# A change to a kernel

A Trainium2 kernel in Tile. Each change is traced through the code before it is run; then its result is given, and at the end why.

## The inputs

The reference program's inputs, by name, type and shape:

~~~text
x: float32 [4, 512, 512]
ctx_2048: float32 [4, 1024, 512]
mask_BxS2_bk0: bool [4, 1024]
g_xattn: float32 [2]
g_ffn: float32 [2]
L0_ffn_router_w: float32 [8, 512]
L0_ffn_wg: float32 [8, 512, 512]
L0_ffn_wu: float32 [8, 512, 512]
L0_ffn_wd: float32 [8, 512, 512]
L1_xattn_Wq: float32 [512, 512]
L1_xattn_bq: float32 [512]
L1_xattn_Wk: float32 [512, 512]
L1_xattn_bk: float32 [512]
L1_xattn_Wv: float32 [512, 512]
L1_xattn_bv: float32 [512]
L1_xattn_Wo: float32 [512, 512]
L1_xattn_bo: float32 [512]
L1_ffn_w1: float32 [8, 512, 2048]
L1_ffn_b1: float32 [8, 2048]
L1_ffn_w2: float32 [8, 2048, 512]
L1_ffn_b2: float32 [8, 512]
~~~

## The kernel

This version passes the check below. Parts that the changes do not touch are left out, as marked.

~~~python
from contextlib import ExitStack
import concourse.bass as bass
import concourse.tile as tile
from concourse import mybir
from concourse.masks import make_identity
from concourse._compat import with_exitstack
FP = mybir.dt.float32
BF = mybir.dt.bfloat16
F8 = mybir.dt.float8e4
U8 = mybir.dt.uint8
U32 = mybir.dt.uint32
AF = mybir.ActivationFunctionType
ALU = mybir.AluOpType
AX = mybir.AxisListType
PSUM = bass.MemoryType.PSUM
P = 128
MAGIC = 12582912.0
NEG = -1.0e30
LN_EPS = 1e-5
Q_EPS = 1e-5
@with_exitstack
def flamingo_kernel(
# ... lines 23 to 47 left out
):
    nc = tc.nc
    B, S, D = x.shape
    M = mem.shape[1]
    E = wgT.shape[0]
    F = w1.shape[2]
    NT = S // P
    NK = D // P
    NM = M // P
    NF = F // P
    NH = 16
    HD = D // NH
    CAP = S // E
    HALF = 512
    def pool(stack, name, bufs=1, side=None, space=None):
        kw = {"name": name, "bufs": bufs}
        if side is not None:
            kw["side"] = side
        if space is not None:
            kw["space"] = space
        return stack.enter_context(tc.tile_pool(**kw))
    const = pool(ctx, "const")
    xpool = pool(ctx, "xres")
    ident = const.tile([P, P], FP, tag="ident", name="ident")
    make_identity(nc, ident)
    ident_bf = const.tile([P, P], BF, tag="ident_bf", name="ident_bf")
    nc.vector.tensor_copy(ident_bf, ident)
    ones = const.tile([P, P], FP, tag="ones", name="ones")
    nc.gpsimd.memset(ones, 1.0)
    magic = const.tile([P, 1], FP, tag="magic", name="magic")
    nc.gpsimd.memset(magic, MAGIC)
    iota_e = const.tile([P, E], FP, tag="iota_e", name="iota_e")
    for e in range(E):
        nc.gpsimd.memset(iota_e[:, e : e + 1], float(e))
    xs = []
    for b in range(B):
        xt = xpool.tile([P, NT, D], FP, tag=f"x{b}", name=f"x{b}")
        xs.append(xt)
    gates = const.tile([P, 4], FP, tag="gates", name="gates")
    graw = const.tile([P, 4], FP, tag="graw", name="graw")
# ... lines 88 to 92 left out
    rT = const.tile([P, NK, E], FP, tag="rT", name="rT")
    nc.gpsimd.dma_start(out=rT, in_=routerT.rearrange("(k p) e -> p k e", p=P))
    bq_t = const.tile([P, NK], FP, tag="bq", name="bq_t")
    nc.gpsimd.dma_start(out=bq_t, in_=bq)
    bk_t = const.tile([P, NK], FP, tag="bk", name="bk_t")
    nc.gpsimd.dma_start(out=bk_t, in_=bk)
    bv_t = const.tile([P, D], FP, tag="bv", name="bv_t")
    nc.gpsimd.dma_start(out=bv_t, in_=bv.to_broadcast([P, D]))
    bo_t = const.tile([P, D], FP, tag="bo", name="bo_t")
    nc.gpsimd.dma_start(out=bo_t, in_=bo.to_broadcast([P, D]))
    b1_t = const.tile([P, E, NF], FP, tag="b1", name="b1_t")
    nc.gpsimd.dma_start(out=b1_t, in_=b1)
    stat = pool(ctx, "stat", bufs=3)
    def ln_stats(b, tag):
        mv = stat.tile([P, NT, 2], FP, tag="mv", name=f"mv_{tag}_{b}")
        for j in range(NT):
            bn = stat.tile([P, 6], FP, tag="bn", name=f"bn_{tag}_{b}_{j}")
            nc.vector.bn_stats(bn, xs[b][:, j, :])
            nc.vector.bn_aggr(mv[:, j, :], bn)
        ve = stat.tile([P, NT], FP, tag="ve", name=f"ve_{tag}_{b}")
        nc.vector.tensor_scalar(ve, mv[:, :, 1], LN_EPS, None, ALU.add)
        s0 = stat.tile([P, NT], FP, tag="s0", name=f"s0_{tag}_{b}")
        nc.scalar.activation(s0, ve, AF.Sqrt)
        r0 = stat.tile([P, NT], FP, tag="r0", name=f"r0_{tag}_{b}")
        nc.vector.reciprocal(r0, s0)
        q0 = stat.tile([P, NT], FP, tag="q0", name=f"q0_{tag}_{b}")
        nc.vector.tensor_tensor(q0, ve, r0, ALU.mult)
        s1 = stat.tile([P, NT], FP, tag="s1", name=f"s1_{tag}_{b}")
        nc.vector.tensor_tensor(s1, s0, q0, ALU.add)
        s2 = stat.tile([P, NT], FP, tag="s2", name=f"s2_{tag}_{b}")
        nc.vector.tensor_scalar(s2, s1, 0.5, None, ALU.mult)
        rstd = stat.tile([P, NT], FP, tag=f"rstd{b}", name=f"rstd_{tag}_{b}", bufs=2)
        nc.vector.reciprocal(rstd, s2)
        mean = stat.tile([P, NT], FP, tag=f"mean{b}", name=f"mean_{tag}_{b}", bufs=2)
        nc.vector.tensor_copy(mean, mv[:, :, 0])
        return mean, rstd
    def normalise(dst, b, j, mean, rstd):
        nc.vector.tensor_scalar(
            dst, xs[b][:, j, :], mean[:, j : j + 1], rstd[:, j : j + 1],
            ALU.subtract, ALU.mult,
        )
    def evacuate(i, dst, src):
        if i % 2:
            nc.vector.tensor_copy(dst, src)
        else:
            nc.scalar.copy(dst, src)
    tern_stack = ctx.enter_context(ExitStack())
    ternp = pool(tern_stack, "tern", side="right")
    tern = {}
    wmean = ternp.tile([P, 3, E], FP, tag="wmean", name="wmean")
    def quantise_weight(k, e, rawp, psp):
        src = (wgT, wuT, wdT)[k]
        raw = rawp.tile([P, NK, D], FP, tag="raw", name=f"raw_{k}_{e}")
        nc.gpsimd.dma_start(out=raw, in_=src[e].rearrange("(c p) f -> p c f", p=P))
        rawf = raw.rearrange("p c f -> p (c f)")
        asum = stat.tile([P, 1], FP, tag="asum", name=f"asum_{k}_{e}")
        nc.vector.tensor_reduce(asum, rawf, AX.X, ALU.add, apply_absolute_value=True)
        tot = psp.tile([P, 512], FP, tag="tot", name=f"tot_{k}_{e}")
        nc.tensor.matmul(tot[:, 0:1], lhsT=ones, rhs=asum, start=True, stop=True)
        m = wmean[:, k, e : e + 1]
        nc.vector.tensor_scalar(m, tot[:, 0:1], 1.0 / (D * D), Q_EPS, ALU.mult, ALU.max)
        sw = stat.tile([P, 1], FP, tag="sw", name=f"sw_{k}_{e}")
        nc.vector.reciprocal(sw, m)
        nc.vector.tensor_scalar(rawf, rawf, sw, 1.0, ALU.mult, ALU.min)
        nc.vector.tensor_scalar(rawf, rawf, -1.0, MAGIC, ALU.max, ALU.add)
        t = ternp.tile([P, NK, D], F8, tag=f"t_{k}_{e}", name=f"t_{k}_{e}")
        nc.scalar.activation(
            t.rearrange("p c f -> p (c f)"), rawf, AF.Copy, bias=-MAGIC, saturate=False
        )
        tern[k, e] = t
    with ExitStack() as st:
        rawp = pool(st, "raw", bufs=2)
        memp = pool(st, "mem")
        wk = pool(st, "a_work", bufs=2)
        ps_s = pool(st, "a_ps_s", bufs=2, space=PSUM)
        ps_t = pool(st, "a_ps_t", bufs=2, space=PSUM)
        ps_o = pool(st, "a_ps_o", bufs=1, space=PSUM)
        scale0 = 1.0 / float(D) ** 0.5
        todo = [(k, e) for e in range(E) for k in range(3)]
        per_tile = -(-len(todo) // (B * NT))
        def load_batch(b):
            nc.sync.dma_start(out=xs[b], in_=x[b].rearrange("(t p) d -> p t d", p=P))
            memT_t = memp.tile([P, NK, M], FP, tag="memT", name=f"memT_{b}", bufs=2)
            nc.sync.dma_start(out=memT_t, in_=memT[b].rearrange("(k p) m -> p k m", p=P))
            mem_t = memp.tile([P, NM, D], FP, tag="mem", name=f"mem_{b}")
            nc.sync.dma_start(out=mem_t, in_=mem[b].rearrange("(c p) d -> p c d", p=P))
            mk8 = wk.tile([P, M], U8, tag="mk8", name=f"mk8_{b}")
            nc.sync.dma_start(out=mk8, in_=mask[b : b + 1, :].to_broadcast([P, M]))
            bias = wk.tile([P, M], FP, tag="mbias", name=f"mbias_{b}")
            nc.vector.tensor_scalar(bias, mk8, -1.0, -NEG / scale0, ALU.add, ALU.mult)
            valid = stat.tile([P, 1], FP, tag="valid", name=f"valid_{b}")
            nc.vector.tensor_reduce(valid, mk8, AX.X, ALU.max)
            gv = stat.tile([P, 1], FP, tag="gv", name=f"gv_{b}")
            nc.vector.tensor_tensor(gv, valid, gate_x0, ALU.mult)
            return memT_t, mem_t, bias, gv
        for b in range(B):
            memT_t, mem_t, bias, gv = load_batch(b)
            mean, rstd = ln_stats(b, "a")
            def scores(j):
                xn = wk.tile([P, D], FP, tag="xn", name=f"a_xn_{b}_{j}")
                normalise(xn, b, j, mean, rstd)
                tp = ps_t.tile([P, NK, P], FP, tag="tp", name=f"a_tp_{b}_{j}")
                for k in range(NK):
                    nc.tensor.transpose(tp[:, k, :], xn[:, bass.ts(k, P)], ident)
                xnT = wk.tile([P, NK, P], FP, tag="xnT", name=f"a_xnT_{b}_{j}")
                nc.scalar.copy(xnT, tp)
                s_ps = ps_s.tile([P, M], FP, tag="s", name=f"a_s_{b}_{j}")
                for n in range(M // HALF):
                    for k in range(NK):
                        nc.tensor.matmul(
                            s_ps[:, bass.ts(n, HALF)], lhsT=xnT[:, k, :],
                            rhs=memT_t[:, k, bass.ts(n, HALF)],
                            start=(k == 0), stop=(k == NK - 1),
                        )
                pr = wk.tile([P, M], FP, tag="pr", name=f"a_pr_{b}_{j}")
                mx = stat.tile([P, 1], FP, tag="mx", name=f"a_mx_{b}_{j}")
                nc.vector.tensor_tensor_reduce(
                    out=pr, in0=s_ps, in1=bias, scale=scale0, scalar=-3.0e38,
                    op0=ALU.add, op1=ALU.max, accum_out=mx,
                )
                nmx = stat.tile([P, 1], FP, tag="nmx", name=f"a_nmx_{b}_{j}")
                nc.vector.tensor_scalar(nmx, mx, -1.0, None, ALU.mult)
                rs = stat.tile([P, 1], FP, tag="rs", name=f"a_rs_{b}_{j}")
                nc.scalar.activation(pr, pr, AF.Exp, bias=nmx, accum_out=rs)
                rr = stat.tile([P, 1], FP, tag="rr", name=f"a_rr_{b}_{j}")
                nc.vector.reciprocal(rr, rs)
                co = stat.tile([P, 1], FP, tag="co", name=f"a_co_{b}_{j}")
                nc.vector.tensor_tensor(co, rr, gv, ALU.mult)
                return pr, co
            def readout(j, pr, co):
                prT = wk.tile([P, NM, P], FP, tag="prT", name=f"a_prT_{b}_{j}")
                for h in range(NM // 4):
                    tp = ps_t.tile([P, 4, P], FP, tag="tp", name=f"a_tp2_{b}_{j}_{h}")
                    for c in range(4):
                        nc.tensor.transpose(
                            tp[:, c, :], pr[:, bass.ts(h * 4 + c, P)], ident
                        )
                    evacuate(h, prT[:, bass.ts(h, 4), :], tp)
                o_ps = ps_o.tile([P, D], FP, tag="o", name=f"a_o_{b}_{j}")
                for c in range(NM):
                    nc.tensor.matmul(
                        o_ps, lhsT=prT[:, c, :], rhs=mem_t[:, c, :],
                        start=(c == 0), stop=(c == NM - 1),
                    )
                nc.vector.scalar_tensor_tensor(
                    xs[b][:, j, :], o_ps, co, xs[b][:, j, :], ALU.mult, ALU.add
                )
            pending = None
            for j in range(NT):
                now = (j, *scores(j))
                for _ in range(per_tile):
                    if todo:
                        quantise_weight(*todo.pop(0), rawp, ps_o)
                if pending is not None:
                    readout(*pending)
                pending = now
            readout(*pending)
    w3_stack = ctx.enter_context(ExitStack())
    w3p = pool(w3_stack, "w3")
    proj = []
    for name, w in (("q", WqT), ("k", WkT), ("v", WvT), ("o", WoT)):
        t = w3p.tile([P, NK, D], FP, tag=f"w{name}", name=f"w_{name}")
        nc.sync.dma_start(out=t, in_=w.rearrange("(k p) o -> p k o", p=P))
        proj.append(t)
    wq_t, wk_t, wv_t, wo_t = proj
    with ExitStack() as st:
        wk = pool(st, "b_work", bufs=2)
        ps_t = pool(st, "b_ps_t", bufs=2, space=PSUM)
        ps_1 = pool(st, "b_ps_1", bufs=1, space=PSUM)
        def spread(src, diag, tag, t):
            dst = wk.tile([P, NK, E, P], BF, tag=tag, name=f"{tag}_{t}")
            for i in range(NK):
                tp = ps_t.tile([P, E, P], FP, tag="tp", name=f"tp_{tag}_{t}_{i}")
                for n in range(2):
                    nc.tensor.matmul(
                        tp[:, bass.ts(n, E // 2), :], lhsT=src[:, bass.ts(i, P)],
                        rhs=diag[:, bass.ts(n, E // 2), :], start=True, stop=True,
                    )
                evacuate(i, dst[:, i], tp)
            return dst
        def up(t, mean, rstd):
            b, j = divmod(t, NT)
            xn = wk.tile([P, D], FP, tag="xn", name=f"b_xn_{t}")
            normalise(xn, b, j, mean, rstd)
            tp = ps_t.tile([P, E, P], FP, tag="tp", name=f"b_tp_{t}")
            for k in range(NK):
                nc.tensor.transpose(tp[:, k, :], xn[:, bass.ts(k, P)], ident)
            xnT = wk.tile([P, NK, P], FP, tag="xnT", name=f"b_xnT_{t}")
            nc.scalar.copy(xnT, tp[:, 0:NK, :])
            lg_ps = ps_1.tile([P, 512], FP, tag="lg", name=f"b_lgp_{t}")
            for k in range(NK):
                nc.tensor.matmul(
                    lg_ps[:, 0:E], lhsT=xnT[:, k, :], rhs=rT[:, k, :],
                    start=(k == 0), stop=(k == NK - 1),
                )
            lg = stat.tile([P, E], FP, tag="lg", name=f"b_lg_{t}")
            nc.vector.tensor_copy(lg, lg_ps[:, 0:E])
            m8 = stat.tile([P, 8], FP, tag="m8", name=f"b_m8_{t}")
            nc.vector.max(m8, lg)
            i8 = stat.tile([P, 8], U32, tag="i8", name=f"b_i8_{t}")
            nc.vector.max_index(i8, m8, lg)
            idx = stat.tile([P, 1], FP, tag="idx", name=f"b_idx_{t}")
            nc.vector.tensor_copy(idx, i8[:, 0:1])
            oh = stat.tile([P, E], FP, tag="oh", name=f"b_oh_{t}")
            nc.vector.tensor_scalar(oh, iota_e, idx, None, ALU.is_equal)
            diag = wk.tile([P, E, P], BF, tag="diag", name=f"b_diag_{t}")
            nc.gpsimd.tensor_tensor(
                diag,
                ident_bf.unsqueeze(1).to_broadcast([P, E, P]),
                oh.unsqueeze(2).to_broadcast([P, E, P]),
                ALU.mult,
            )
            ws3 = stat.tile([P, 3, E], FP, tag="ws3", name=f"b_ws3_{t}")
            nc.vector.tensor_tensor(
                ws3, wmean, oh.unsqueeze(1).to_broadcast([P, 3, E]), ALU.mult
            )
            ws = stat.tile([P, 3], FP, tag="ws", name=f"b_ws_{t}")
            nc.vector.tensor_reduce(ws, ws3, AX.X, ALU.add)
            am = stat.tile([P, 1], FP, tag="am", name=f"b_am_{t}")
            nc.vector.tensor_reduce(am, xn, AX.X, ALU.max, apply_absolute_value=True)
            amc = stat.tile([P, 1], FP, tag="amc", name=f"b_amc_{t}")
            nc.vector.tensor_scalar(amc, am, Q_EPS, None, ALU.max)
            ra = stat.tile([P, 1], FP, tag="ra", name=f"b_ra_{t}")
            nc.vector.reciprocal(ra, amc)
            sx = stat.tile([P, 1], FP, tag="sx", name=f"b_sx_{t}")
            nc.vector.tensor_scalar(sx, ra, 127.0, None, ALU.mult)
            xz = wk.tile([P, D], FP, tag="xz", name=f"b_xz_{t}")
            nc.vector.tensor_scalar(xz, xn, sx, MAGIC, ALU.mult, ALU.add)
            xi = wk.tile([P, D], BF, tag="xi", name=f"b_xi_{t}")
            nc.vector.tensor_scalar(xi, xz, -MAGIC, 127.0, ALU.add, ALU.min)
            xm = spread(xi, diag, "xm", t)
            g_ps = ps_1.tile([P, D], FP, tag="g", name=f"b_g_{t}")
            u_ps = ps_1.tile([P, D], FP, tag="u", name=f"b_u_{t}")
            for e in range(E):
                for i in range(NK):
                    first, last = e == 0 and i == 0, e == E - 1 and i == NK - 1
                    nc.tensor.matmul(
                        g_ps, lhsT=xm[:, i, e, :], rhs=tern[0, e][:, i, :],
                        start=first, stop=last,
                    )
                    nc.tensor.matmul(
                        u_ps, lhsT=xm[:, i, e, :], rhs=tern[1, e][:, i, :],
                        start=first, stop=last,
                    )
            r = wk.tile([P, D], FP, tag="r", name=f"b_r_{t}")
            nc.scalar.activation(r, g_ps, AF.Relu)
            h = wk.tile([P, D], FP, tag="h", name=f"b_h_{t}")
            nc.vector.tensor_tensor(h, u_ps, r, ALU.mult)
            nc.vector.tensor_tensor(h, h, r, ALU.mult)
            hm = stat.tile([P, 1], FP, tag="hm", name=f"b_hm_{t}")
            nc.vector.tensor_reduce(hm, h, AX.X, ALU.max, apply_absolute_value=True)
            sc2 = stat.tile([P, 2], FP, tag="sc2", name=f"b_sc2_{t}")
            nc.vector.tensor_scalar(sc2, ws[:, 0:2], amc, 1.0 / 127.0, ALU.mult, ALU.mult)
            c1 = stat.tile([P, 1], FP, tag="c1", name=f"b_c1_{t}")
            nc.vector.tensor_scalar(
                c1, sc2[:, 1:2], sc2[:, 0:1], sc2[:, 0:1], ALU.mult, ALU.mult
            )
            hc = stat.tile([P, 1], FP, tag="hc", name=f"b_hc_{t}")
            nc.vector.tensor_scalar(hc, hm, c1, Q_EPS, ALU.mult, ALU.max)
            rh = stat.tile([P, 1], FP, tag="rh", name=f"b_rh_{t}")
            nc.vector.reciprocal(rh, hc)
            kh = stat.tile([P, 1], FP, tag="kh", name=f"b_kh_{t}")
            nc.vector.tensor_scalar(kh, rh, 127.0, c1, ALU.mult, ALU.mult)
            hz = wk.tile([P, D], FP, tag="hz", name=f"b_hz_{t}")
            nc.scalar.activation(hz, h, AF.Identity, bias=magic, scale=kh)
            hi = wk.tile([P, D], BF, tag="hi", name=f"b_hi_{t}")
            nc.vector.tensor_scalar(hi, hz, -MAGIC, 127.0, ALU.add, ALU.min)
            cd = stat.tile([P, 1], FP, tag="cd", name=f"b_cd_{t}")
            nc.vector.tensor_scalar(cd, hc, 1.0 / 127.0, ws[:, 2:3], ALU.mult, ALU.mult)
            cg = stat.tile([P, 1], FP, tag="cg", name=f"b_cg_{t}")
            nc.vector.tensor_tensor(cg, cd, gate_f0, ALU.mult)
            return hi, diag, cg
        def down(t, hi, diag, cg):
            b, j = divmod(t, NT)
            hm = spread(hi, diag, "hmask", t)
            y_ps = ps_1.tile([P, D], FP, tag="y", name=f"b_y_{t}")
            for e in range(E):
                for i in range(NK):
                    nc.tensor.matmul(
                        y_ps, lhsT=hm[:, i, e, :], rhs=tern[2, e][:, i, :],
                        start=(e == 0 and i == 0), stop=(e == E - 1 and i == NK - 1),
                    )
            nc.vector.scalar_tensor_tensor(
                xs[b][:, j, :], y_ps, cg, xs[b][:, j, :], ALU.mult, ALU.add
            )
        pending = None
        for t in range(B * NT):
            if t % NT == 0:
                mean, rstd = ln_stats(t // NT, "b")
            now = (t, *up(t, mean, rstd))
            if pending is not None:
                down(*pending)
            pending = now
        down(*pending)
    tern_stack.close()
    with ExitStack() as st:
        big = pool(st, "c_big")
        wk = pool(st, "c_work", bufs=2)
        ps_s = ps_t = pool(st, "c_ps_r", bufs=7, space=PSUM)
        ps_o = pool(st, "c_ps_o", bufs=1, space=PSUM)
        scale1 = 1.0 / float(HD) ** 0.5
        ET = mybir.EngineType
        st.enter_context(
            tc.manual_schedule(engines={ET.PE, ET.Activation, ET.DVE, ET.Pool})
        )
        NG = B * NK
        U = 16
        AHEAD = 21
        LAG = 4
        ones_bf = big.tile([P, P], BF, tag="ones_bf", name="c_ones_bf")
        nc.gpsimd.memset(ones_bf, 1.0)
        pieces = []
        for i in range(2):
            t = big.tile([P, NT, 4, HD], BF, tag=f"pc{i}", name=f"c_pc_{i}")
            nc.gpsimd.memset(t, 0.0)
            pieces.append(t)
        memT_of, kT_of, qT_of, v_of, oT_of = {}, {}, {}, {}, {}
        mxn_of, mT_of, e_of, acc_of, ou_of, rec_of = {}, {}, {}, {}, {}, {}
        stats_of, xn_of, xnT_of = {}, {}, {}
        o_bank = ps_o.tile([P, S], FP, tag="o", name="c_o")
        def load_memory(b):
            t = big.tile([P, NK, M], FP, tag="memT", name=f"c_memT_{b}")
            nc.sync.dma_start(out=t, in_=memT[b].rearrange("(k p) m -> p k m", p=P))
            memT_of[b] = t
        def normalise_q(b, j):
            if j == 0:
                xnT_of[b] = [
                    big.tile([P, 2, S], FP, tag="e", name=f"c_xnT_{b}_{i}", bufs=EB)
                    for i in range(2)
                ]
            xn_of[b, j] = wk.tile([P, D], FP, tag="xn", name=f"c_xn_{b}_{j}")
            normalise(xn_of[b, j], b, j, *stats_of[b])
        def turn_q(b, j):
            xn = xn_of.pop((b, j))
            tp = ps_s.tile([P, 4, P], FP, tag="s", name=f"c_tpx_{b}_{j}")
            for k in range(NK):
                nc.tensor.transpose(tp[:, k, :], xn[:, bass.ts(k, P)], ident)
            for i in range(2):
                evacuate(i, xnT_of[b][i][:, :, bass.ts(j, P)], tp[:, 2 * i : 2 * i + 2, :])
        def project_q(b):
            xnT = xnT_of.pop(b)
            for o in range(NK):
                ps = ps_s.tile([P, 512], FP, tag="s", name=f"c_q_{b}_{o}")
# ... lines 436 to 440 left out
                qT = big.tile([P, S], FP, tag="qT", name=f"c_qT_{b}_{o}", bufs=6)
# ... lines 442 to 445 left out
        def project_k(g):
            b, o = divmod(g, NK)
            kT = big.tile([P, M], FP, tag="kT", name=f"c_kT_{g}", bufs=3)
            for n in range(M // HALF):
                ps = ps_s.tile([P, 512], FP, tag="s", name=f"c_k_{g}_{n}")
# ... lines 451 to 460 left out
        def project_v(b):
            for c in range(NM):
                v = big.tile([P, D], FP, tag=f"v{c}", name=f"c_v_{b}_{c}")
                ps = ps_s.tile([P, 512], FP, tag="s", name=f"c_vp_{b}_{c}")
                for k in range(NK):
                    nc.tensor.matmul(
                        ps, lhsT=memT_of[b][:, k, bass.ts(c, P)], rhs=wv_t[:, k, :],
                        start=(k == 0), stop=(k == NK - 1),
                    )
                nc.vector.tensor_tensor(v, ps, bv_t, ALU.add)
                v_of[b, c] = v
        def project_out(b):
            for j in range(NT):
                ps = ps_s.tile([P, 512], FP, tag="s", name=f"c_out_{b}_{j}")
# ... lines 475 to 479 left out
                y = wk.tile([P, D], FP, tag="xn", name=f"c_y_{b}_{j}")
# ... lines 481 to 484 left out
        def score_pairs(t):
# ... lines 486 to 491 left out
            if u < NG * U:
# ... lines 493 to 495 left out
                if ks == 0:
                    mxn_of[gs] = stat.tile(
# ... lines 498 to 501 left out
            for i in todo_s:
                r = slice(i * HD, (i + 1) * HD)
                s_of[i] = ps_s.tile([P, HALF], FP, tag="s", name=f"c_s_{u}_{i}")
# ... lines 505 to 508 left out
            for i in todo_t:
                r = slice(i * HD, i * HD + 3)
                t_of[i] = ps_t.tile([P, S], FP, tag="s", name=f"c_t_{t}_{i}")
# ... lines 512 to 520 left out
            if todo_t:
                e_of[t] = big.tile([P, 2, S], FP, tag="e", name=f"c_e_{t}", bufs=EB)
# ... lines 523 to 528 left out
        def split_maxima(g):
            mxn, pc = mxn_of.pop(g), pieces[g % 2]
            mm = stat.tile([P, NT, 4], FP, tag="cmm", name=f"c_mm_{g}")
            nc.vector.tensor_tensor(mm, mxn[:, 0], mxn[:, 1], ALU.max)
            nm = stat.tile([P, NT, 4], FP, tag="cnm", name=f"c_nm_{g}")
            nc.gpsimd.tensor_scalar(nm, mm, -1.0, None, ALU.mult)
            for i in range(3):
                nc.gpsimd.tensor_copy(pc[:, :, :, i], nm)
                if i < 2:
                    nc.gpsimd.tensor_tensor(nm, nm, pc[:, :, :, i], ALU.subtract)
        def turn_maxima(g):
            tp = ps_s.tile([P, NT, P], BF, tag="s", name=f"c_mtp_{g}")
            for j in range(NT):
                nc.tensor.transpose(
                    tp[:, j, :], pieces[g % 2][:, j].rearrange("p i d -> p (i d)"), ident_bf
                )
            mT = wk.tile([P, S], BF, tag="mT", name=f"c_mT_{g}")
            nc.scalar.copy(mT, tp.rearrange("p j q -> p (j q)"))
            mT_of[g] = mT
        def weigh(g, c, h):
# ... lines 549 to 557 left out
            if c == NM - 1 and h == 1:
                ou_of[g] = wk.tile([P, S], FP, tag="ou", name=f"c_ou_{g}")
                nc.scalar.copy(ou_of[g], o_bank)
        def add_chunks(t):
            g, k = divmod(t, U)
            c, p = divmod(k, 2)
            if c % 4 == 0:
                return
            if c % 4 == 1:
                acc = big.tile([P, 2, S], FP, tag="acc", name=f"c_acc_{t}", bufs=4)
                acc_of[g, c // 4, p] = acc
                nc.gpsimd.tensor_tensor(acc, e_of[t - 2], e_of[t], ALU.add)
            else:
                acc = acc_of[g, c // 4, p]
                nc.gpsimd.tensor_tensor(acc, acc, e_of[t], ALU.add)
        def sum_chunks(g, h):
            ps = ps_s.tile([P, S], FP, tag="s", name=f"c_sum_{g}_{h}")
            for i in range(4):
                nc.tensor.matmul(
                    ps[i * HD : (i + 1) * HD, :], lhsT=ones[:, 0:HD],
                    rhs=acc_of[g, h, i // 2][:, i % 2, :], start=True, stop=True,
                )
            if h == 0:
                rec_of[g] = wk.tile([P, S], FP, tag="rec", name=f"c_rec_{g}", bufs=1)
                nc.scalar.copy(rec_of[g], ps)
            else:
                nc.vector.tensor_tensor(rec_of[g], rec_of[g], ps, ALU.add)
        def divide(g, q):
            rq = rec_of[g][:, bass.ts(q, P)]
            nc.vector.reciprocal(rq, rq)
            if q == NT - 1:
                oT = big.tile([P, S], FP, tag="oT", name=f"c_oT_{g}", bufs=5)
                nc.gpsimd.tensor_tensor(oT, ou_of.pop(g), rec_of[g], ALU.mult)
                oT_of[g] = oT
        EB = 9
        LEAD = AHEAD + 2
# ... lines 594 to 640 left out
    with ExitStack() as st:
        big = pool(st, "d_big")
        wp = pool(st, "d_w", bufs=9)
        wk = pool(st, "d_work", bufs=2)
        ps_t = pool(st, "d_ps_t", bufs=2, space=PSUM)
        ps_h = pool(st, "d_ps_h", bufs=3, space=PSUM)
        ps_o = pool(st, "d_ps_o", bufs=2, space=PSUM)
        NW = 4
        FW = F // NW
        xnT = big.tile([P, NK, B, S], FP, tag="xnT", name="d_xnT")
        for b in range(B):
            mean, rstd = ln_stats(b, "d")
            for j in range(NT):
                xn = wk.tile([P, D], FP, tag="xn", name=f"d_xn_{b}_{j}")
                normalise(xn, b, j, mean, rstd)
                tp = ps_t.tile([P, NK, P], FP, tag="tp", name=f"d_tp_{b}_{j}")
# ... lines 657 to 659 left out
        for e in range(E):
            w1c, w2c = [], []
            for n in range(NW):
                t = wp.tile([P, NK, FW], FP, tag="w", name=f"d_w1_{e}_{n}")
# ... lines 664 to 667 left out
            for n in range(NW):
                t = wp.tile([P, NF // NW, D], FP, tag="w", name=f"d_w2_{e}_{n}")
# ... lines 670 to 673 left out
            b2_t = wk.tile([P, D], FP, tag="b2", name=f"d_b2_{e}")
            nc.gpsimd.dma_start(out=b2_t, in_=b2[e : e + 1, :].to_broadcast([P, D]))
            hT = wk.tile([P, NF, B * CAP], FP, tag="hT", name=f"d_hT_{e}")
            for f in range(NF):
                ps = ps_h.tile([P, 512], FP, tag="h", name=f"d_h_{e}_{f}")
# ... lines 679 to 691 left out
            for half in range(B * CAP // P):
                ps = ps_o.tile([P, D], FP, tag="o", name=f"d_o_{e}_{half}")
# ... lines 694 to 709 left out
def kernel(**inputs):
# ... lines 711 to 714 left out
    E, _, F = a["L1_ffn_w1"].shape
# ... lines 716 to 741 left out
    args = [
        nc.dram_tensor(k, v.shape, mybir.dt.from_np(v.dtype), kind="ExternalInput").ap()
        for k, v in arrays.items()
    ]
    args.append(nc.dram_tensor("out_0", a["x"].shape, FP, kind="ExternalOutput").ap())
# ... lines 747 to 751 left out
~~~

## The check

Each version is built for the chip and then run in the instruction-level simulator with its race detector on. The run must end, and the outputs must be finite and agree with the reference within bounds. A version can fail by a data race, a semaphore race, a deadlock, NaN or inf, wrong values, a read of memory that it has not written, or a refusal by the build. The simulator fills memory that was never written with NaN and refuses most reads of bytes that still belong to an earlier tile. Tile gives a tile its slot at its first write; tiles of one tag take their slots in the order in which the code first writes them, while other ready work may be reordered; a deadlock over slots is found when the kernel is built.

## Change 1, to the kernel above

~~~diff
--- before.py
+++ after.py
@@ -136,10 +136,20 @@
             nc.vector.tensor_copy(dst, src)
         else:
             nc.scalar.copy(dst, src)
-    tern_stack = ctx.enter_context(ExitStack())
-    ternp = pool(tern_stack, "tern", side="right")
-    tern = {}
-    wmean = ternp.tile([P, 3, E], FP, tag="wmean", name="wmean")
+    NQ = B * NT
+    NS = NQ + E - 1
+    RW = 2 * D + 4
+    sort_stack = ctx.enter_context(ExitStack())
+    sortp = pool(sort_stack, "sort", side="right")
+    tern_d = tc.dram_tile([E * P, 3 * NK * D], U8, name="tern_d")
+    rows_d = tc.dram_tile([NS * P, RW], U8, name="rows_d")
+    y_d = tc.dram_tile([NS * P, D], FP, name="y_d")
+    wmean = sortp.tile([P, 3, E], FP, tag="wmean", name="wmean")
+    idx_all = sortp.tile([P, NQ], FP, tag="idx_all", name="idx_all")
+    pos = sortp.tile([P, NQ], U32, tag="pos", name="pos")
+    widx = sortp.tile([P, NS], U32, tag="widx", name="widx")
+    ws_all = sortp.tile([P, NS, 3], FP, tag="ws_all", name="ws_all")
+    rows = [sortp.tile([P, RW], U8, tag=f"row{t}", name=f"row_{t}") for t in range(NQ)]
     def quantise_weight(k, e, rawp, psp):
         src = (wgT, wuT, wdT)[k]
         raw = rawp.tile([P, NK, D], FP, tag="raw", name=f"raw_{k}_{e}")
@@ -155,11 +165,56 @@
         nc.vector.reciprocal(sw, m)
         nc.vector.tensor_scalar(rawf, rawf, sw, 1.0, ALU.mult, ALU.min)
         nc.vector.tensor_scalar(rawf, rawf, -1.0, MAGIC, ALU.max, ALU.add)
-        t = ternp.tile([P, NK, D], F8, tag=f"t_{k}_{e}", name=f"t_{k}_{e}")
-        nc.scalar.activation(
-            t.rearrange("p c f -> p (c f)"), rawf, AF.Copy, bias=-MAGIC, saturate=False
+        t = rawp.tile([P, NK * D], F8, tag="tern", name=f"t_{k}_{e}")
+        nc.scalar.activation(t, rawf, AF.Copy, bias=-MAGIC, saturate=False)
+        nc.scalar.dma_start(
+            out=tern_d[bass.ts(e, P), bass.ts(k, NK * D)], in_=t.bitcast(U8)
         )
-        tern[k, e] = t
+    def route(b, wk, ps_t, ps_o):
+        mean, rstd = ln_stats(b, "b")
+        am = stat.tile([P, NT], FP, tag="am", name=f"b_am_{b}")
+        xns = []
+        for j in range(NT):
+            t = b * NT + j
+            xn = wk.tile([P, D], FP, tag=f"bxn{j}", name=f"b_xn_{t}", bufs=1)
+            xns.append(xn)
+            normalise(xn, b, j, mean, rstd)
+            nc.vector.tensor_reduce(
+                am[:, j : j + 1], xn, AX.X, ALU.max, apply_absolute_value=True
+            )
+            tp = ps_t.tile([P, NK, P], FP, tag="tp", name=f"b_tp_{t}")
+            for k in range(NK):
+                nc.tensor.transpose(tp[:, k, :], xn[:, bass.ts(k, P)], ident)
+            xnT = wk.tile([P, NK, P], FP, tag="xnT", name=f"b_xnT_{t}")
+            nc.scalar.copy(xnT, tp)
+            lg_ps = ps_o.tile([P, 512], FP, tag="tot", name=f"b_lgp_{t}")
+            for k in range(NK):
+                nc.tensor.matmul(
+                    lg_ps[:, 0:E], lhsT=xnT[:, k, :], rhs=rT[:, k, :],
+                    start=(k == 0), stop=(k == NK - 1),
+                )
+            lg = stat.tile([P, E], FP, tag="lg", name=f"b_lg_{t}")
+            nc.vector.tensor_copy(lg, lg_ps[:, 0:E])
+            m8 = stat.tile([P, 8], FP, tag="m8", name=f"b_m8_{t}")
+            nc.vector.max(m8, lg)
+            i8 = stat.tile([P, 8], U32, tag="i8", name=f"b_i8_{t}")
+            nc.vector.max_index(i8, m8, lg)
+            nc.vector.tensor_copy(idx_all[:, t : t + 1], i8[:, 0:1])
+        amc = stat.tile([P, NT], FP, tag="amc", name=f"b_amc_{b}")
+        nc.vector.tensor_scalar(amc, am, Q_EPS, None, ALU.max)
+        ra = stat.tile([P, NT], FP, tag="ra", name=f"b_ra_{b}")
+        nc.vector.reciprocal(ra, amc)
+        sx = stat.tile([P, NT], FP, tag="sx", name=f"b_sx_{b}")
+        nc.vector.tensor_scalar(sx, ra, 127.0, None, ALU.mult)
+        for j in range(NT):
+            t = b * NT + j
+            nc.vector.tensor_scalar(
+                xns[j], xns[j], sx[:, j : j + 1], MAGIC, ALU.mult, ALU.add
+            )
+            nc.vector.tensor_scalar(
+                rows[t][:, 0 : 2 * D].bitcast(BF), xns[j], -MAGIC, 127.0, ALU.add, ALU.min
+            )
+            nc.gpsimd.tensor_copy(rows[t][:, 2 * D : RW].bitcast(FP), amc[:, j : j + 1])
     with ExitStack() as st:
         rawp = pool(st, "raw", bufs=2)
         memp = pool(st, "mem")
@@ -247,6 +302,7 @@
                     readout(*pending)
                 pending = now
             readout(*pending)
+            route(b, wk, ps_t, ps_o)
     w3_stack = ctx.enter_context(ExitStack())
     w3p = pool(w3_stack, "w3")
     proj = []
@@ -257,134 +313,190 @@
     wq_t, wk_t, wv_t, wo_t = proj
     with ExitStack() as st:
         wk = pool(st, "b_work", bufs=2)
+        wt_p = pool(st, "b_wt", bufs=3)
+        with ExitStack() as st2:
+            ps_1 = pool(st2, "b_ps_1", bufs=1, space=PSUM)
+            zero = wk.tile([P, RW], U8, tag="zero", name="b_zero", bufs=1)
+            nc.gpsimd.memset(zero, 0)
+            for i in range(NS):
+                nc.sync.dma_start(out=rows_d[bass.ts(i, P), :], in_=zero)
+            earlier = wk.tile([P, P], BF, tag="earlier", name="b_earlier", bufs=1)
+            nc.gpsimd.memset(earlier, 1.0)
+            nc.gpsimd.affine_select(
+                out=earlier, in_=earlier, compare_op=ALU.is_gt, fill=0.0, base=0,
+                pattern=[[1, P]], channel_multiplier=-1,
+            )
+            ones_b = wk.tile([P, P], BF, tag="ones_b", name="b_ones", bufs=1)
+            nc.gpsimd.memset(ones_b, 1.0)
+            lane = wk.tile([P, 1], FP, tag="lane", name="b_lane", bufs=1)
+            nc.gpsimd.iota(
+                lane, pattern=[[0, 1]], base=0, channel_multiplier=1,
+                allow_small_or_imprecise_dtypes=True,
+            )
+            first = wk.tile([P, NS], FP, tag="first", name="b_first", bufs=1)
+            nc.gpsimd.iota(
+                first, pattern=[[P, NS]], base=0, channel_multiplier=0,
+                allow_small_or_imprecise_dtypes=True,
+            )
+            oh = wk.tile([P, NQ, E], BF, tag="oh", name="b_oh", bufs=1)
+            nc.vector.tensor_tensor(
+                oh, iota_e.unsqueeze(1).to_broadcast([P, NQ, E]),
+                idx_all.unsqueeze(2).to_broadcast([P, NQ, E]), ALU.is_equal,
+            )
+            cnt_ps = ps_1.tile([P, NQ, E], FP, tag="cnt", name="b_cntp")
+            nc.tensor.matmul(cnt_ps, lhsT=ones_b, rhs=oh, start=True, stop=True)
+            rank_ps = ps_1.tile([P, NQ, E], FP, tag="rank", name="b_rankp")
+            nc.tensor.matmul(rank_ps, lhsT=earlier, rhs=oh, start=True, stop=False)
+            for t in range(NQ - 1):
+                n = NQ - 1 - t
+                nc.tensor.matmul(
+                    rank_ps[:, t + 1 : NQ, :], lhsT=ones_b,
+                    rhs=oh[:, t : t + 1, :].to_broadcast([P, n, E]),
+                    start=False, stop=(n == 1),
+                )
+            cnt = stat.tile([P, E], FP, tag="cnt", name="b_cnt", bufs=1)
+            nc.vector.tensor_reduce(
+                cnt, cnt_ps.rearrange("p t e -> p e t"), AX.X, ALU.add
+            )
+            n1 = stat.tile([P, E], FP, tag="n1", name="b_n1", bufs=1)
+            nc.vector.tensor_scalar(
+                n1, cnt, 1.0 / P, (P - 1.0) / P - 0.5 + 0.5 / P, ALU.mult, ALU.add
+            )
+            n2 = stat.tile([P, E], FP, tag="n2", name="b_n2", bufs=1)
+            nc.vector.tensor_scalar(n2, n1, MAGIC, None, ALU.add)
+            room = stat.tile([P, E], FP, tag="room", name="b_room", bufs=1)
+            nc.vector.tensor_scalar(room, n2, -MAGIC, float(P), ALU.add, ALU.mult)
+            ends = stat.tile([P, E], FP, tag="ends", name="b_ends", bufs=1)
+            nc.vector.tensor_copy(ends[:, 0:1], room[:, 0:1])
+            for e in range(1, E):
+                nc.vector.tensor_tensor(
+                    ends[:, e : e + 1], ends[:, e - 1 : e], room[:, e : e + 1], ALU.add
+                )
+            off = stat.tile([P, E], FP, tag="off", name="b_off", bufs=1)
+            nc.vector.tensor_tensor(off, ends, room, ALU.subtract)
+            place = wk.tile([P, NQ, E], FP, tag="place", name="b_place", bufs=1)
+            nc.vector.tensor_tensor(
+                place, rank_ps, off.unsqueeze(1).to_broadcast([P, NQ, E]), ALU.add
+            )
+            nc.vector.tensor_tensor(place, place, oh, ALU.mult)
+            posf = stat.tile([P, NQ], FP, tag="posf", name="b_posf", bufs=1)
+            nc.vector.tensor_reduce(posf, place, AX.X, ALU.add)
+            nc.vector.tensor_copy(pos, posf)
+            for t in range(NQ):
+                nc.gpsimd.indirect_dma_start(
+                    out=rows_d[:, :],
+                    out_offset=bass.IndirectOffsetOnAxis(ap=pos[:, t : t + 1], axis=0),
+                    in_=rows[t][:, :], in_offset=None,
+                )
+            over = wk.tile([P, NS, E - 1], FP, tag="over", name="b_over", bufs=1)
+            nc.vector.tensor_tensor(
+                over, first.unsqueeze(2).to_broadcast([P, NS, E - 1]),
+                ends[:, 0 : E - 1].unsqueeze(1).to_broadcast([P, NS, E - 1]), ALU.is_ge,
+            )
+            expert = stat.tile([P, NS], FP, tag="expert", name="b_expert", bufs=1)
+            nc.vector.tensor_reduce(expert, over, AX.X, ALU.add)
+            widf = stat.tile([P, NS], FP, tag="widf", name="b_widf", bufs=1)
+            nc.vector.tensor_scalar(widf, expert, float(P), lane, ALU.mult, ALU.add)
+            nc.vector.tensor_copy(widx, widf)
+            ohs = wk.tile([P, NS, E], FP, tag="ohs", name="b_ohs", bufs=1)
+            nc.vector.tensor_tensor(
+                ohs, iota_e.unsqueeze(1).to_broadcast([P, NS, E]),
+                expert.unsqueeze(2).to_broadcast([P, NS, E]), ALU.is_equal,
+            )
+            for k in range(3):
+                wsk = wk.tile([P, NS, E], FP, tag="wsk", name=f"b_wsk_{k}", bufs=1)
+                nc.vector.tensor_tensor(
+                    wsk, ohs, wmean[:, k].unsqueeze(1).to_broadcast([P, NS, E]), ALU.mult
+                )
+                nc.vector.tensor_reduce(ws_all[:, :, k], wsk, AX.X, ALU.add)
         ps_t = pool(st, "b_ps_t", bufs=2, space=PSUM)
-        ps_1 = pool(st, "b_ps_1", bufs=1, space=PSUM)
-        def spread(src, diag, tag, t):
-            dst = wk.tile([P, NK, E, P], BF, tag=tag, name=f"{tag}_{t}")
-            for i in range(NK):
-                tp = ps_t.tile([P, E, P], FP, tag="tp", name=f"tp_{tag}_{t}_{i}")
-                for n in range(2):
-                    nc.tensor.matmul(
-                        tp[:, bass.ts(n, E // 2), :], lhsT=src[:, bass.ts(i, P)],
-                        rhs=diag[:, bass.ts(n, E // 2), :], start=True, stop=True,
-                    )
-                evacuate(i, dst[:, i], tp)
+        ps_g = pool(st, "b_ps_g", bufs=2, space=PSUM)
+        def turn(src, tag, i):
+            tp = ps_t.tile([P, NK, P], BF, tag="tp", name=f"b_tp_{tag}_{i}")
+            for k in range(NK):
+                nc.tensor.transpose(tp[:, k, :], src[:, bass.ts(k, P)], ident_bf)
+            dst = wk.tile([P, NK, P], BF, tag=tag, name=f"b_{tag}_{i}")
+            nc.scalar.copy(dst, tp)
             return dst
-        def up(t, mean, rstd):
-            b, j = divmod(t, NT)
-            xn = wk.tile([P, D], FP, tag="xn", name=f"b_xn_{t}")
-            normalise(xn, b, j, mean, rstd)
-            tp = ps_t.tile([P, E, P], FP, tag="tp", name=f"b_tp_{t}")
+        def up(i):
+            row = wk.tile([P, RW], U8, tag="row", name=f"b_row_{i}", bufs=3)
+            nc.sync.dma_start(out=row, in_=rows_d[bass.ts(i, P), :])
+            wt = wt_p.tile([P, 3 * NK * D], U8, tag="wt", name=f"b_wt_{i}")
+            nc.gpsimd.indirect_dma_start(
+                out=wt[:, :], out_offset=None, in_=tern_d[:, :],
+                in_offset=bass.IndirectOffsetOnAxis(ap=widx[:, i : i + 1], axis=0),
+            )
+            w = wt.bitcast(F8).rearrange("p (k c f) -> p k c f", k=3, c=NK)
+            amc = row[:, 2 * D : RW].bitcast(FP)
+            ws = ws_all[:, i, :]
+            xT = turn(row[:, 0 : 2 * D].bitcast(BF), "xT", i)
+            g_ps = ps_g.tile([P, D], FP, tag="g", name=f"b_g_{i}")
+            u_ps = ps_g.tile([P, D], FP, tag="u", name=f"b_u_{i}")
             for k in range(NK):
-                nc.tensor.transpose(tp[:, k, :], xn[:, bass.ts(k, P)], ident)
-            xnT = wk.tile([P, NK, P], FP, tag="xnT", name=f"b_xnT_{t}")
-            nc.scalar.copy(xnT, tp[:, 0:NK, :])
-            lg_ps = ps_1.tile([P, 512], FP, tag="lg", name=f"b_lgp_{t}")
+                nc.tensor.matmul(
+                    g_ps, lhsT=xT[:, k, :], rhs=w[:, 0, k, :],
+                    start=(k == 0), stop=(k == NK - 1),
+                )
             for k in range(NK):
                 nc.tensor.matmul(
-                    lg_ps[:, 0:E], lhsT=xnT[:, k, :], rhs=rT[:, k, :],
+                    u_ps, lhsT=xT[:, k, :], rhs=w[:, 1, k, :],
                     start=(k == 0), stop=(k == NK - 1),
                 )
-            lg = stat.tile([P, E], FP, tag="lg", name=f"b_lg_{t}")
-            nc.vector.tensor_copy(lg, lg_ps[:, 0:E])
-            m8 = stat.tile([P, 8], FP, tag="m8", name=f"b_m8_{t}")
-            nc.vector.max(m8, lg)
-            i8 = stat.tile([P, 8], U32, tag="i8", name=f"b_i8_{t}")
-            nc.vector.max_index(i8, m8, lg)
-            idx = stat.tile([P, 1], FP, tag="idx", name=f"b_idx_{t}")
-            nc.vector.tensor_copy(idx, i8[:, 0:1])
-            oh = stat.tile([P, E], FP, tag="oh", name=f"b_oh_{t}")
-            nc.vector.tensor_scalar(oh, iota_e, idx, None, ALU.is_equal)
-            diag = wk.tile([P, E, P], BF, tag="diag", name=f"b_diag_{t}")
-            nc.gpsimd.tensor_tensor(
-                diag,
-                ident_bf.unsqueeze(1).to_broadcast([P, E, P]),
-                oh.unsqueeze(2).to_broadcast([P, E, P]),
-                ALU.mult,
-            )
-            ws3 = stat.tile([P, 3, E], FP, tag="ws3", name=f"b_ws3_{t}")
-            nc.vector.tensor_tensor(
-                ws3, wmean, oh.unsqueeze(1).to_broadcast([P, 3, E]), ALU.mult
-            )
-            ws = stat.tile([P, 3], FP, tag="ws", name=f"b_ws_{t}")
-            nc.vector.tensor_reduce(ws, ws3, AX.X, ALU.add)
-            am = stat.tile([P, 1], FP, tag="am", name=f"b_am_{t}")
-            nc.vector.tensor_reduce(am, xn, AX.X, ALU.max, apply_absolute_value=True)
-            amc = stat.tile([P, 1], FP, tag="amc", name=f"b_amc_{t}")
-            nc.vector.tensor_scalar(amc, am, Q_EPS, None, ALU.max)
-            ra = stat.tile([P, 1], FP, tag="ra", name=f"b_ra_{t}")
-            nc.vector.reciprocal(ra, amc)
-            sx = stat.tile([P, 1], FP, tag="sx", name=f"b_sx_{t}")
-            nc.vector.tensor_scalar(sx, ra, 127.0, None, ALU.mult)
-            xz = wk.tile([P, D], FP, tag="xz", name=f"b_xz_{t}")
-            nc.vector.tensor_scalar(xz, xn, sx, MAGIC, ALU.mult, ALU.add)
-            xi = wk.tile([P, D], BF, tag="xi", name=f"b_xi_{t}")
-            nc.vector.tensor_scalar(xi, xz, -MAGIC, 127.0, ALU.add, ALU.min)
-            xm = spread(xi, diag, "xm", t)
-            g_ps = ps_1.tile([P, D], FP, tag="g", name=f"b_g_{t}")
-            u_ps = ps_1.tile([P, D], FP, tag="u", name=f"b_u_{t}")
-            for e in range(E):
-                for i in range(NK):
-                    first, last = e == 0 and i == 0, e == E - 1 and i == NK - 1
-                    nc.tensor.matmul(
-                        g_ps, lhsT=xm[:, i, e, :], rhs=tern[0, e][:, i, :],
-                        start=first, stop=last,
-                    )
-                    nc.tensor.matmul(
-                        u_ps, lhsT=xm[:, i, e, :], rhs=tern[1, e][:, i, :],
-                        start=first, stop=last,
-                    )
-            r = wk.tile([P, D], FP, tag="r", name=f"b_r_{t}")
+            r = wk.tile([P, D], FP, tag="r", name=f"b_r_{i}")
             nc.scalar.activation(r, g_ps, AF.Relu)
-            h = wk.tile([P, D], FP, tag="h", name=f"b_h_{t}")
+            h = wk.tile([P, D], FP, tag="h", name=f"b_h_{i}")
             nc.vector.tensor_tensor(h, u_ps, r, ALU.mult)
             nc.vector.tensor_tensor(h, h, r, ALU.mult)
-            hm = stat.tile([P, 1], FP, tag="hm", name=f"b_hm_{t}")
+            hm = stat.tile([P, 1], FP, tag="hm", name=f"b_hm_{i}")
             nc.vector.tensor_reduce(hm, h, AX.X, ALU.max, apply_absolute_value=True)
-            sc2 = stat.tile([P, 2], FP, tag="sc2", name=f"b_sc2_{t}")
+            sc2 = stat.tile([P, 2], FP, tag="sc2", name=f"b_sc2_{i}")
             nc.vector.tensor_scalar(sc2, ws[:, 0:2], amc, 1.0 / 127.0, ALU.mult, ALU.mult)
-            c1 = stat.tile([P, 1], FP, tag="c1", name=f"b_c1_{t}")
+            c1 = stat.tile([P, 1], FP, tag="c1", name=f"b_c1_{i}")
             nc.vector.tensor_scalar(
                 c1, sc2[:, 1:2], sc2[:, 0:1], sc2[:, 0:1], ALU.mult, ALU.mult
             )
-            hc = stat.tile([P, 1], FP, tag="hc", name=f"b_hc_{t}")
+            hc = stat.tile([P, 1], FP, tag="hc", name=f"b_hc_{i}")
             nc.vector.tensor_scalar(hc, hm, c1, Q_EPS, ALU.mult, ALU.max)
-            rh = stat.tile([P, 1], FP, tag="rh", name=f"b_rh_{t}")
+            rh = stat.tile([P, 1], FP, tag="rh", name=f"b_rh_{i}")
             nc.vector.reciprocal(rh, hc)
-            kh = stat.tile([P, 1], FP, tag="kh", name=f"b_kh_{t}")
+            kh = stat.tile([P, 1], FP, tag="kh", name=f"b_kh_{i}")
             nc.vector.tensor_scalar(kh, rh, 127.0, c1, ALU.mult, ALU.mult)
-            hz = wk.tile([P, D], FP, tag="hz", name=f"b_hz_{t}")
+            hz = wk.tile([P, D], FP, tag="hz", name=f"b_hz_{i}")
             nc.scalar.activation(hz, h, AF.Identity, bias=magic, scale=kh)
-            hi = wk.tile([P, D], BF, tag="hi", name=f"b_hi_{t}")
+            hi = wk.tile([P, D], BF, tag="hi", name=f"b_hi_{i}")
             nc.vector.tensor_scalar(hi, hz, -MAGIC, 127.0, ALU.add, ALU.min)
-            cd = stat.tile([P, 1], FP, tag="cd", name=f"b_cd_{t}")
+            cd = stat.tile([P, 1], FP, tag="cd", name=f"b_cd_{i}")
             nc.vector.tensor_scalar(cd, hc, 1.0 / 127.0, ws[:, 2:3], ALU.mult, ALU.mult)
-            cg = stat.tile([P, 1], FP, tag="cg", name=f"b_cg_{t}")
+            cg = stat.tile([P, 1], FP, tag="cg", name=f"b_cg_{i}")
             nc.vector.tensor_tensor(cg, cd, gate_f0, ALU.mult)
-            return hi, diag, cg
-        def down(t, hi, diag, cg):
-            b, j = divmod(t, NT)
-            hm = spread(hi, diag, "hmask", t)
-            y_ps = ps_1.tile([P, D], FP, tag="y", name=f"b_y_{t}")
-            for e in range(E):
-                for i in range(NK):
-                    nc.tensor.matmul(
-                        y_ps, lhsT=hm[:, i, e, :], rhs=tern[2, e][:, i, :],
-                        start=(e == 0 and i == 0), stop=(e == E - 1 and i == NK - 1),
-                    )
-            nc.vector.scalar_tensor_tensor(
-                xs[b][:, j, :], y_ps, cg, xs[b][:, j, :], ALU.mult, ALU.add
-            )
+            return w, hi, cg
+        def down(i, w, hi, cg):
+            hT = turn(hi, "hT", i)
+            y_ps = ps_g.tile([P, D], FP, tag="y", name=f"b_y_{i}")
+            for k in range(NK):
+                nc.tensor.matmul(
+                    y_ps, lhsT=hT[:, k, :], rhs=w[:, 2, k, :],
+                    start=(k == 0), stop=(k == NK - 1),
+                )
+            y = wk.tile([P, D], FP, tag="y", name=f"b_ys_{i}")
+            nc.vector.tensor_scalar(y, y_ps, cg, None, ALU.mult)
+            nc.sync.dma_start(out=y_d[bass.ts(i, P), :], in_=y)
         pending = None
-        for t in range(B * NT):
-            if t % NT == 0:
-                mean, rstd = ln_stats(t // NT, "b")
-            now = (t, *up(t, mean, rstd))
+        for i in range(NS):
+            now = (i, *up(i))
             if pending is not None:
                 down(*pending)
             pending = now
         down(*pending)
-    tern_stack.close()
+        for t in range(NQ):
+            b, j = divmod(t, NT)
+            back = wk.tile([P, D], FP, tag="back", name=f"b_back_{t}", bufs=4)
+            nc.gpsimd.indirect_dma_start(
+                out=back[:, :], out_offset=None, in_=y_d[:, :],
+                in_offset=bass.IndirectOffsetOnAxis(ap=pos[:, t : t + 1], axis=0),
+            )
+            nc.vector.tensor_tensor(xs[b][:, j, :], xs[b][:, j, :], back, ALU.add)
+    sort_stack.close()
     with ExitStack() as st:
         big = pool(st, "c_big")
         wk = pool(st, "c_work", bufs=2)
~~~

### Trace

1. Hunks in order.
   - Setup: the `tern` tiles are replaced by three DRAM tiles (`tern_d`, `rows_d`, `y_d`) and by `wmean`, `idx_all`, `pos`, `widx`, `ws_all` and `rows` in the right-side pool `sort`.
   - `quantise_weight`: the fp8 tile moves to `rawp` tag `tern` and is stored to `tern_d` from the Activation queue.
   - `route`: new; normalise, router argmax and int8-range rows, with tags `bxn{j}`, `xnT`, `tp`, `tot`.
   - Phase a: `route(b, wk, ps_t, ps_o)` after the last `readout`.
   - Phase b: counting sort in PSUM tags `cnt` and `rank`, a scatter, per-slot `up`/`down`, then a gather back.
   - Close: `sort_stack.close()` replaces `tern_stack.close()`.

2. Shapes. `o_bank` is `[P, S]` fp32 in a pool beside seven others, so S = 512 and NT = 4. The old `tp` halves of `E // 2` by 128 fp32 point to one bank each, so E = 8. The xn tiles give D = 512 and NK = 4. B is set in the caller, which is partly left out; take B = 4 as a sample, so NQ = 16, NS = 23, RW = 1028.

3. Is `tern_d` complete before it is gathered? `todo` holds 24 pairs and `per_tile` is ceil(24/16) = 2 over 16 tiles, so all are popped in phase a. Each stores rows e*128..e*128+127, columns k*2048..k*2048+2047, together 1024 by 6144 bytes. Row e*128+p, column k*2048+c*512+f holds weight row c*128+p, and the reader's view `"p (k c f) -> p k c f"` inverts exactly that. The gather names `tern_d[:, :]`, so it overlaps every store, and Tile tracks the dependency.

4. `route`, b = 0. It follows `readout(*pending)`, so `xs[b]` already holds the attention residual, the value which the old phase b normalised. `am` is reduced from `xn` before the later in-place `xns[j] * sx + MAGIC`. Four distinct `bxn` tags with one buffer each hold the four tiles until the second loop. The next batch rewrites them in the same order, so no slot cycle forms. `lg_ps` takes `ps_o` tag `tot`, `[P, 512]`, as in quantise; each use is evacuated by the following copy. PSUM in phase a stays at 4 + 2 + 2 banks.

5. Row bytes. Bytes 0..1023 receive 512 bf16 integers; bytes 1024..1027 receive `amc` as fp32. Offset 1024 is a multiple of 4, which meets the Trainium skill's SBUF rule that an operand starts at a multiple of its element size. Magnitudes up to 127 are exact in bf16. The two writes cover all 1028 bytes before the scatter reads them.

6. Rank. `affine_select` keeps 1 where j - p > 0, so `earlier[p, j]` is 1 for p < j, and `lhsT=earlier` gives in output row j the count of earlier lanes. The first matmul covers all 128 columns with `start=True`. Trip t = 0 adds the totals of tile 0 to tiles 1..15, t = 7 adds tile 7 to 8..15, and t = 14 adds tile 14 to tile 15 with `stop=True`. Columns left without a stop flag are a possible concern; the skill's PSUM page says `last_mm` has no observable effect and that bits stay set until the next `first_mm`. `cnt` and `rank` are separate tiles and therefore separate banks, so the start of one cannot clear the other.

7. Rounding up. The constant is 127/128 - 0.5 + 1/256 = 0.49609375. A count of 0 gives 0.496, rounding to 0; 1 gives 0.504, rounding to 1; 128 gives 1.496, rounding to 1; 129 gives 1.504, rounding to 2. The add of MAGIC is an instruction of its own with an fp32 output, so rounding happens there. The sum of ceilings is at most NQ + E*127/128, whose floor is NQ + 7 = NS. Positions therefore stay below NS*128 = 2944.

8. Are positions unique? `place` is rank plus the expert's `off`, masked by `oh`, so one nonzero candidate per token survives the sum. Experts occupy disjoint ranges and ranks within one are distinct, which meets the DMA page's warning about repeated scatter indices. The copy to U32 is of exact integers. Only one input of `place` is in PSUM.

9. Slot to expert. `first >= ends[e]` is counted over 7 experts, so the result is 0..7, and an empty expert with an equal end is skipped correctly. Slots past the last end get 7. `widx` is at most 7*128 + 127 = 1023, inside `tern_d`.

10. DRAM order. The zero fills are issued from SP and the scatters from Pool; the skill says that queue placement orders no DMAs, so a wait is needed. Each scatter names `rows_d[:, :]` and each fill a slice of that same Tile tile, so the write-after-write dependency is recorded. The `up` reads of `rows_d` slices depend on all scatters likewise. All 23 slices of `y_d` are written before the gathers, which name the whole of `y_d`.

11. Can padding rows make NaN or inf? They are zero bytes, so x = 0 and `amc` = 0.0. Then `c1` = 0, `hc` = max(0, 1e-5), `rh` = 1e5, `kh` = 0, `hz` = MAGIC, `hi` = 0 and y = 0. Everything remains finite, and no `pos` points at such a row.

12. PSUM and operands in phase b. `st2` closes its two banks before `ps_t` (2) and `ps_g` (3 tags by 2 = 6) open; the sum is 8. `turn` transposes bf16 into a bf16 tile, as the skill requires of transposes, with unit step and 128-element runs, so every pair fills an aligned word. The bf16-by-fp8 matmul pairing is the same operand types as `xm` with `tern`. The GpSimd additions touch no PSUM.

13. Slots in the slot loop. At i = 0 `up(0)` takes wt slot 0; `up(1)` takes slot 1, then `down(0)` reads slot 0; `up(2)` takes slot 2, then `down(1)` reads slot 1; `up(3)` reuses slot 0, released by `down(0)` earlier in code order. `hi` has two buffers: `up(2)` rewrites slot 0 after `down(0)`. `cg` has three. The last trip, i = 22, is finished by the trailing `down(*pending)`.

14. Space. The right side drops from 48 KiB of ternary tiles to about 17 KiB of rows plus small tables. Phase a gains 8 KiB of `bxn` and 4 KiB of `tern`, less than that. Phase b loses the 8 KiB-per-buffer `xm` and `hmask`, and gains 18 KiB of `wt` and 8 KiB of `back`. No sum grows.

15. Arithmetic against the old code: `sc2`, `c1`, `kh` and `cg` are formed by the same expressions, now from gathered `amc` and `ws_all`. The residual add is split into a multiply and a later add, at most a rounding-level difference. `back` for tile t is gathered with the same `pos` column that scattered it.

16. Weighing: no fault was found on the printed lines. The riskiest new access is the read of `rows_d` after the indirect scatters over zero fills from another queue. It is closed by `out=rows_d[:, :]`, which overlaps every fill and read. The forecast is a pass, with remaining doubt over how indirect DMAs on DRAM tiles are checked.

Verdict before the run: it passes the check (chance of passing: 77 in 100).

### Result

The version passed the check. It also gave the right result on a Trainium2 chip.

## Why change 1 passed

A near version produced NaN or inf:

~~~text
NonfiniteError: row_1_119 has 1 nan elements, 0.0015199416342412452%
~~~

From that version to this one:

~~~diff
--- before.py
+++ after.py
@@ -139,9 +139,9 @@
     NQ = B * NT
     NS = NQ + E - 1
-    RW = D + 2
+    RW = 2 * D + 4
     sort_stack = ctx.enter_context(ExitStack())
     sortp = pool(sort_stack, "sort", side="right")
     tern_d = tc.dram_tile([E * P, 3 * NK * D], U8, name="tern_d")
-    rows_d = tc.dram_tile([NS * P, RW], BF, name="rows_d")
+    rows_d = tc.dram_tile([NS * P, RW], U8, name="rows_d")
     y_d = tc.dram_tile([NS * P, D], FP, name="y_d")
     wmean = sortp.tile([P, 3, E], FP, tag="wmean", name="wmean")
@@ -150,5 +150,5 @@
     widx = sortp.tile([P, NS], U32, tag="widx", name="widx")
     ws_all = sortp.tile([P, NS, 3], FP, tag="ws_all", name="ws_all")
-    rows = [sortp.tile([P, RW], BF, tag=f"row{t}", name=f"row_{t}") for t in range(NQ)]
+    rows = [sortp.tile([P, RW], U8, tag=f"row{t}", name=f"row_{t}") for t in range(NQ)]
     def quantise_weight(k, e, rawp, psp):
         src = (wgT, wuT, wdT)[k]
@@ -212,6 +212,8 @@
                 xns[j], xns[j], sx[:, j : j + 1], MAGIC, ALU.mult, ALU.add
             )
-            nc.vector.tensor_scalar(rows[t][:, 0:D], xns[j], -MAGIC, 127.0, ALU.add, ALU.min)
-            nc.gpsimd.tensor_copy(rows[t][:, D:RW].bitcast(FP), amc[:, j : j + 1])
+            nc.vector.tensor_scalar(
+                rows[t][:, 0 : 2 * D].bitcast(BF), xns[j], -MAGIC, 127.0, ALU.add, ALU.min
+            )
+            nc.gpsimd.tensor_copy(rows[t][:, 2 * D : RW].bitcast(FP), amc[:, j : j + 1])
     with ExitStack() as st:
         rawp = pool(st, "raw", bufs=2)
@@ -315,6 +317,6 @@
         with ExitStack() as st2:
             ps_1 = pool(st2, "b_ps_1", bufs=1, space=PSUM)
-            zero = wk.tile([P, RW], BF, tag="zero", name="b_zero", bufs=1)
-            nc.gpsimd.memset(zero, 0.0)
+            zero = wk.tile([P, RW], U8, tag="zero", name="b_zero", bufs=1)
+            nc.gpsimd.memset(zero, 0)
             for i in range(NS):
                 nc.sync.dma_start(out=rows_d[bass.ts(i, P), :], in_=zero)
@@ -418,5 +420,5 @@
             return dst
         def up(i):
-            row = wk.tile([P, RW], BF, tag="row", name=f"b_row_{i}", bufs=3)
+            row = wk.tile([P, RW], U8, tag="row", name=f"b_row_{i}", bufs=3)
             nc.sync.dma_start(out=row, in_=rows_d[bass.ts(i, P), :])
             wt = wt_p.tile([P, 3 * NK * D], U8, tag="wt", name=f"b_wt_{i}")
@@ -426,7 +428,7 @@
             )
             w = wt.bitcast(F8).rearrange("p (k c f) -> p k c f", k=3, c=NK)
-            amc = row[:, D:RW].bitcast(FP)
+            amc = row[:, 2 * D : RW].bitcast(FP)
             ws = ws_all[:, i, :]
-            xT = turn(row, "xT", i)
+            xT = turn(row[:, 0 : 2 * D].bitcast(BF), "xT", i)
             g_ps = ps_g.tile([P, D], FP, tag="g", name=f"b_g_{i}")
             u_ps = ps_g.tile([P, D], FP, tag="u", name=f"b_u_{i}")
~~~

The place most easily broken is the packed row: 512 bf16 integers followed by an fp32 `amc` in one tile. The near version declared it with `RW = D + 2` and `rows = [sortp.tile([P, RW], BF, ...`, then wrote `rows[t][:, D:RW].bitcast(FP)`. The two fp32 halves then sit in elements that the tile calls bf16. The low half is arbitrary mantissa bits; where its eight exponent positions are all ones and its fraction is nonzero, it reads as a bf16 NaN although `amc` is an ordinary number.

The message fits. One element is 0.0015199416342412452% of 65792, which is 128 x 514, a `[P, D + 2]` tile with D = 512. The name `row_1_119` points to `row_1`, the tile of t = 1. That the bad element is the low half of an `amc` is likely; the message names no column.

In the passing version `RW = 2 * D + 4` and `U8` make the container plain bytes, which have no NaN. Floats appear only through `rows[t][:, 0 : 2 * D].bitcast(BF)` and `rows[t][:, 2 * D : RW].bitcast(FP)`, and through the same two views of `row` in `up`, each matching what is stored there. The simulator tests most operands that an instruction or a DMA reads, this scatter's source among them, in the dtype of the view through which they are read; the scatter's `in_=rows[t][:, :]` takes no bitcast, so in the near version that view is bf16. No skill page states this rule. The bytes are the same either way, so harm from the near version on a chip is unlikely; not run.

The trace in hindsight. The forecast was right, but the guard went unnamed. Step 5 came nearest: it checked offset 1024 for alignment and that both writes cover all 1028 bytes, but did not ask why the container is `U8`. Step 11 looked for NaN only in padding rows. Step 16 placed the main risk in DMA order on `rows_d`, which is not what broke the near version. Step 2 guessed B = 4 because the caller is partly left out; D = 512 is confirmed by the message (514 = D + 2). The pass settles step 16's doubt about indirect DMAs on DRAM tiles for this kernel: the check accepted them, and the chip run gave the right result.

To carry over. When a change packs values of two dtypes into one tile, check whether the bits of one, read in the dtype of a view through which an instruction or a DMA reads them (the tile's declared dtype where there is no bitcast), can form a NaN; here a byte-typed tile with a bitcast per field avoided it.
